# Router logits on the tensor engine: place in the shared schedule and shape of the matmuls

A Trainium2 kernel in raw Bass, reviewed for correctness before it was run.

## The reference

~~~python
import numpy as np
import jax
import jax.numpy as jnp
def _softmax(x, axis=-1):
    return jax.nn.softmax(x, axis=axis)
def _gelu(x):
    return jax.nn.gelu(x, approximate=True)
def _silu(x):
    return jax.nn.silu(x)
def _sigmoid(x):
    return jax.nn.sigmoid(x)
def _layernorm(x, axis=-1, eps=1e-05):
    m = jnp.mean(x, axis=axis, keepdims=True)
    v = jnp.var(x, axis=axis, keepdims=True)
    return (x - m) / jnp.sqrt(v + eps)
def _scatter_add(tgt, idx, src, axis=0):
    return tgt.at[idx].add(src)
def _segment_sum(src, seg, n):
    return jax.ops.segment_sum(src, seg, n)
kernel_name = 'mk_xattn_ffn_d1_seqx_r4_4917d7'
def setup_inputs(seed: int=0):
    np.random.seed(seed)
    _w = jnp.asarray
    def _rec_inputs():
        import jax
        import jax.numpy as jnp
        _rk = jax.random.key(seed)
        x = 7.22e-05 + 1 * jax.random.normal(jax.random.fold_in(_rk, 1), (16, 256, 256), jnp.float32)
        _lenS = 256 - jax.random.randint(jax.random.fold_in(_rk, 7), (16,), 0, max(1, 256 // 4) + 1, jnp.int32)
        _lenS2 = 256 - jax.random.randint(jax.random.fold_in(_rk, 8), (16,), 0, max(1, 256 // 4) + 1, jnp.int32)
        _ctx_768P = jax.random.normal(jax.random.fold_in(_rk, 11), (16, 16, 192), jnp.float32)
        _ctx_768c = jax.random.dirichlet(jax.random.fold_in(_rk, 511), 0.3 * jnp.ones((16,), jnp.float32), (16, 256))
        _ctx_768t = jnp.einsum('bsk,bkd->bsd', _ctx_768c, _ctx_768P)
        _ctx_768t = _ctx_768t * jax.lax.rsqrt(jnp.mean(jnp.square(_ctx_768t)) + 1e-12) * 0.953939
        ctx_768 = -0.000191848 + 0.999787 * (_ctx_768t + 0.3 * jax.random.normal(jax.random.fold_in(_rk, 611), (16, 256, 192), jnp.float32))
        return (x, ctx_768)
    x, ctx_768 = _rec_inputs()
    def _L0_xattn_setup():
        import jax, jax.numpy as jnp
        import numpy as np
        HEADS = 16
        DIM_HEAD = 64
        QUERY_DIM = 256
        CONTEXT_DIM = 192
        INNER = HEADS * DIM_HEAD
        SCALE = DIM_HEAD ** (-0.5)
        key = jax.random.key(seed)
        ks = jax.random.split(key, 7)
        B, Sq, Skv = (4, 512, 512)
        x = jax.random.normal(ks[0], (B, Sq, QUERY_DIM), dtype=jnp.float32)
        context = jax.random.normal(ks[1], (B, Skv, CONTEXT_DIM), dtype=jnp.float32)
        w_q = jax.random.normal(ks[2], (QUERY_DIM, INNER), dtype=jnp.float32) / np.sqrt(QUERY_DIM)
        w_k = jax.random.normal(ks[3], (CONTEXT_DIM, INNER), dtype=jnp.float32) / np.sqrt(CONTEXT_DIM)
        w_v = jax.random.normal(ks[4], (CONTEXT_DIM, INNER), dtype=jnp.float32) / np.sqrt(CONTEXT_DIM)
        w_o = jax.random.normal(ks[5], (INNER, QUERY_DIM), dtype=jnp.float32) / np.sqrt(INNER)
        b_o = jax.random.normal(ks[6], (QUERY_DIM,), dtype=jnp.float32) * 0.02
        return {'x': x, 'context': context, 'w_q': w_q, 'w_k': w_k, 'w_v': w_v, 'w_o': w_o, 'b_o': b_o}
    _L0_xattn_all = _L0_xattn_setup()
    _L0_xattn_in = {k: v for k, v in _L0_xattn_all.items() if k in ('w_q', 'w_k', 'w_v', 'w_o', 'b_o')}
    del _L0_xattn_all
    def _L0_ffn_setup():
        import math
        import jax, jax.numpy as jnp
        import numpy as np
        D_MODEL = 256
        D_HIDDEN = 1024
        N_EXPERTS = 8
        TOP_K = 2
        CAPACITY_FACTOR = 1.25
        key = jax.random.key(seed)
        ks = jax.random.split(key, 8)
        s = 0.02
        x = jax.random.normal(ks[0], (4, 512, D_MODEL), dtype=jnp.float32)
        router_w = jax.random.normal(ks[1], (D_MODEL, N_EXPERTS), dtype=jnp.float32) * s
        router_b = jnp.zeros((N_EXPERTS,), dtype=jnp.float32)
        w1 = jax.random.normal(ks[2], (N_EXPERTS, D_MODEL, D_HIDDEN), dtype=jnp.float32) * s
        b1 = jnp.zeros((N_EXPERTS, D_HIDDEN), dtype=jnp.float32)
        w2 = jax.random.normal(ks[3], (N_EXPERTS, D_HIDDEN, D_MODEL), dtype=jnp.float32) * s
        b2 = jnp.zeros((N_EXPERTS, D_MODEL), dtype=jnp.float32)
        return {'x': x, 'router_w': router_w, 'router_b': router_b, 'w1': w1, 'b1': b1, 'w2': w2, 'b2': b2}
    _L0_ffn_all = _L0_ffn_setup()
    _L0_ffn_in = {k: v for k, v in _L0_ffn_all.items() if k in ('router_w', 'router_b', 'w1', 'b1', 'w2', 'b2')}
    del _L0_ffn_all
    return {'x': x, 'ctx_768': ctx_768, 'L0_xattn_w_q': _L0_xattn_in['w_q'], 'L0_xattn_w_k': _L0_xattn_in['w_k'], 'L0_xattn_w_v': _L0_xattn_in['w_v'], 'L0_xattn_w_o': _L0_xattn_in['w_o'], 'L0_xattn_b_o': _L0_xattn_in['b_o'], 'L0_ffn_router_w': _L0_ffn_in['router_w'], 'L0_ffn_router_b': _L0_ffn_in['router_b'], 'L0_ffn_w1': _L0_ffn_in['w1'], 'L0_ffn_b1': _L0_ffn_in['b1'], 'L0_ffn_w2': _L0_ffn_in['w2'], 'L0_ffn_b2': _L0_ffn_in['b2']}
def reference(x, ctx_768, L0_xattn_w_q, L0_xattn_w_k, L0_xattn_w_v, L0_xattn_w_o, L0_xattn_b_o, L0_ffn_router_w, L0_ffn_router_b, L0_ffn_w1, L0_ffn_b1, L0_ffn_w2, L0_ffn_b2):
    import jax
    import jax.numpy as jnp
    def _L0_xattn_ref(x, context, w_q, w_k, w_v, w_o, b_o):
        import jax, jax.numpy as jnp
        import numpy as np
        HEADS = 16
        DIM_HEAD = 64
        QUERY_DIM = 256
        CONTEXT_DIM = 192
        INNER = HEADS * DIM_HEAD
        SCALE = DIM_HEAD ** (-0.5)
        B, Sq, _ = x.shape
        Skv = context.shape[1]
        q = (x @ w_q).reshape(B, Sq, HEADS, DIM_HEAD).transpose(0, 2, 1, 3)
        k = (context @ w_k).reshape(B, Skv, HEADS, DIM_HEAD).transpose(0, 2, 1, 3)
        v = (context @ w_v).reshape(B, Skv, HEADS, DIM_HEAD).transpose(0, 2, 1, 3)
        sim = jnp.einsum('bhid,bhjd->bhij', q, k) * SCALE
        attn = jax.nn.softmax(sim, axis=-1)
        out = jnp.einsum('bhij,bhjd->bhid', attn, v)
        out = out.transpose(0, 2, 1, 3).reshape(B, Sq, INNER)
        return out @ w_o + b_o
    def _L0_ffn_ref(x, router_w, router_b, w1, b1, w2, b2):
        import math
        import jax, jax.numpy as jnp
        import numpy as np
        D_MODEL = 256
        D_HIDDEN = 1024
        N_EXPERTS = 8
        TOP_K = 2
        CAPACITY_FACTOR = 1.25
        B, T, D = x.shape
        N = B * T
        E = N_EXPERTS
        capacity = max(1, math.ceil(N / E * CAPACITY_FACTOR))
        x_flat = x.reshape(N, D)
        logits = x_flat.astype(jnp.float32) @ router_w + router_b
        gates = jax.nn.softmax(logits, axis=-1)
        _, topk_idx = jax.lax.top_k(gates, TOP_K)
        expert_mask = jax.nn.one_hot(topk_idx, E, dtype=jnp.int32).sum(1)
        pos = jnp.cumsum(expert_mask, axis=0) - 1
        expert_mask = expert_mask * (pos < capacity)
        valid = expert_mask > 0
        pos_c = jnp.where(valid, pos, capacity)
        e_idx = jnp.broadcast_to(jnp.arange(E), (N, E))
        dispatched = x_flat[:, None, :] * valid[:, :, None].astype(x.dtype)
        buf = jnp.zeros((E, capacity + 1, D), x.dtype).at[e_idx.ravel(), pos_c.ravel()].add(dispatched.reshape(N * E, D))
        buf = buf[:, :capacity]
        h = jax.nn.gelu(jnp.einsum('ecd,edh->ech', buf, w1) + b1[:, None, :], approximate=False)
        out = jnp.einsum('ech,ehd->ecd', h, w2) + b2[:, None, :]
        pos_g = jnp.minimum(pos_c, capacity - 1)
        gathered = out[e_idx, pos_g]
        weights = (gates * valid).astype(x.dtype)
        y = jnp.einsum('ned,ne->nd', gathered, weights)
        return y.reshape(B, T, D)
    x = x + _L0_xattn_ref(_layernorm(x, axis=-1), ctx_768, L0_xattn_w_q, L0_xattn_w_k, L0_xattn_w_v, L0_xattn_w_o, L0_xattn_b_o)
    x = x + _L0_ffn_ref(_layernorm(x, axis=-1), L0_ffn_router_w, L0_ffn_router_b, L0_ffn_w1, L0_ffn_b1, L0_ffn_w2, L0_ffn_b2)
    return x
_drawn_inputs = setup_inputs
def setup_inputs(seed=0):
    import zlib
    import numpy as np
    out = dict(_drawn_inputs(seed))
    spreads = {'L0_ffn_router_b': (0.0, 0.522), 'L0_ffn_b1': (0.0, 0.8), 'L0_ffn_b2': (0.0, 0.451)}
    factors = {'L0_xattn_b_o': 3.004, 'L0_ffn_w1': 2.932, 'L0_ffn_w2': 2.731}
    for name, (base, spread) in spreads.items():
        noise = np.random.default_rng([zlib.crc32(name.encode()), seed]).standard_normal(out[name].shape)
        drawn = base * np.exp(spread * noise) if base else spread * noise
        out[name] = jnp.asarray(drawn.astype(out[name].dtype))
    for name, factor in factors.items():
        out[name] = (out[name] * factor).astype(out[name].dtype)
    return out
~~~

## The kernel before

This version passed the check below.

Parts that the change does not touch are left out, as marked.

~~~python
from contextlib import ExitStack
import concourse.bass as bass
from concourse import mybir
F32 = mybir.dt.float32
F32R = mybir.dt.float32r
BF16 = mybir.dt.bfloat16
I32 = mybir.dt.int32
ALU = mybir.AluOpType
ACT = mybir.ActivationFunctionType
AX = mybir.AxisListType
P = 128
B, S, D = 16, 256, 256
CD = 192
HD = 64
INNER = 1024
PAIRS = INNER // P
ST = S // P
DC = D // P
NE, HID = 8, 1024
HC = HID // P
N = B * S
CAP = -(-N * 5 // (NE * 4))
ET = CAP // P
EPS = 1e-5
SCALE = HD ** -0.5
BIG = 65536.0
ID, GATE = D, D + 1
ROW = D + 1 + NE
HALF = CAP // 2
PERIODS = B * PAIRS // 2
PER_B = PAIRS // 2
UNITS = 4
XRING = 4
TURNS = -(-ET // 2)
TURN_AFTER = (3, 5, 7)
WSPLITS = 4
SPLITS = [(0, 0, 256), (1, 0, 256), (0, 256, 512), (1, 256, 512), (0, 512, 1024), (1, 512, 1024)]
VSPLITS = [(2, 0, 512), (2, 512, 1024), (3, 0, 512), (3, 512, 1024)]
assert CAP == ET * P and CAP % 2 == 0 and HALF <= 512
def timeline():
    def steps(names, n):
        return [(name, n) for name in names.split()]
    xt, q, k = "xt xt_hi xt_lo", "q q_hi q_lo", "k k_hi k_lo"
    half = ("inv0 norm0 norm1", "inv1 norm2 norm3")
    pv = "pv a_hi a_lo"
    out = steps("ln1_stats ln1_root ctx ln1", 0) + steps("split_hi split_lo", 0) + steps("split_hi split_lo", 1)
    out += [("warm", 28), *steps(xt, 0), ("warm", 8)]
    out += steps("split_hi split_lo", 2) + steps("split_hi split_lo", 3) + steps(q, 0) + steps(k, 0)
    out += [*steps("q q_hi", 1), ("vsplit", 0), ("ctx", 1), *steps("scores max0 max1 exp0", 0), ("q_lo", 1),
            *steps("max2 max3", 0), ("split_hi", 4), *steps(k, 1), ("exp1", 0), ("split_lo", 4),
            *steps("exp2 exp3 v v_sb", 0), ("split_hi", 5), *steps(half[0], 0)]
    for m in range(1, PERIODS - 2):
        b, r = divmod(m, PER_B)
        out += steps("scores max0 max1 exp0 exp1", m)
        if r == 1 and 3 <= b:
            out += [("rank", b - 3)]
        if r == 1 and 2 <= b:
            out += [("x2add", ST * (b - 2) + 1)]
        out += [("split_lo", 5)] if m == 1 else []
        out += steps("max2 max3", m)
        out += steps(pv, m - 2) if m >= 2 else []
        if 3 <= b:
            out += {0: [("bias", b - 3)], 2: [("slot", b - 3)]}.get(r, [])
        if r == 1 and 2 <= b:
            out += steps("ln2_stats ln2_root", b - 2) + steps(q, m + 1) + steps(half[1], m - 1)
        else:
            out += steps(half[1], m - 1) + (steps("ln1_stats ln1_root", 1) if m == 1 else []) + steps(q, m + 1)
        if 3 <= b:
            out += {0: [("shift", b - 3)], 2: [("keys", b - 3)]}.get(r, [])
        out += steps("turn0 copy0", m - 1) + [("exp2", m)] + steps(k, m + 1) + steps(half[0], m)
        out += steps("turn1 copy1", m - 1) + steps("exp3 v", m)
        if r == 0 and b + 1 < B:
            out += [("ctx", b + 1)]
        out += {1: [("vsplit", 1)], 2: [("ln1", 1), ("constants", 0)], 3: [("residual", 0), ("residual", 1)],
                4: [("vsplit", 2)], 5: [("vsplit", 3)]}.get(m, [])
        if 3 <= b:
            out += {0: steps("gate_exp gate", b - 3), 3: steps("pick scatter", b - 3)}.get(r, [])
        if r == 1 and 2 <= b:
            out += [("ln2", b - 2)]
        if r == 3 and b + 2 < B:
            out += [("ln1", b + 2), ("residual", b + 2)]
        out += [*steps("turn2 copy2", m - 1), ("v_sb", m)]
        if r == (1 if b else 2) and b + 1 < B:
            out += steps(xt, b + 1)
        if r == 2 and 2 <= b:
            out += steps("x2t x2t_sb", b - 2)
        if r == 2 and b + 2 < B:
            out += steps("ln1_stats ln1_root", b + 2)
        if r == 2 and 1 <= b:
            out += steps("o x2add", ST * (b - 1))
        if r == 0 and 2 <= b:
            out += [("o", ST * (b - 2) + 1)]
        if r == 3 and 2 <= b:
            out += [("logits", b - 2)]
        out += steps("turn3 copy3", m - 1)
        if r == 1 and 3 <= b:
            out += [("pos", b - 3)]
    c, d, e, m = B - 3, B - 2, B - 1, PERIODS - 2
    out += [*steps("scores max0 max1 exp0 exp1 max2 max3", m), *steps(pv, m - 2), ("slot", c - 1),
            *steps(half[1], m - 1), *steps(q, m + 1), ("keys", c - 1), *steps("turn0 copy0", m - 1), ("exp2", m),
            *steps(k, m + 1), *steps("x2t x2t_sb", c), *steps(half[0], m), *steps("turn1 copy1", m - 1),
            *steps("exp3 v", m), *steps("logits bias shift", c), *steps(half[1], m), *steps("turn2 copy2", m - 1),
            ("v_sb", m), *steps("o", ST * d), *steps("gate_exp gate", c), ("w_hi", 0), ("w_hi", 1),
            ("x2add", ST * d), ("rank", c), *steps("turn3 copy3", m - 1)]
    m += 1
    out += [("w_lo", 0), ("w_lo", 1), *steps("scores max0 max1 exp0 exp1 max2 max3", m), ("pv", m - 2), ("pos", c),
            ("a_hi", m - 2), *steps("turn0 copy0", m - 1), ("exp2", m), *steps("pick scatter", c - 1),
            ("a_lo", m - 2), *steps("turn1 copy1", m - 1), ("exp3", m), *steps(half[0], m),
            *steps("turn2 copy2", m - 1), *steps("turn3 copy3", m - 1), *steps("v v_sb", m), *steps("slot keys", c),
            *steps("turn0 copy0", m), *steps("turn1 copy1", m), *steps(half[1], m), ("o", ST * d + 1),
            ("pick", c), ("x2add", ST * d + 1), *steps("ln2_stats ln2_root", d), *steps(pv, m - 1),
            *steps("turn2 copy2", m), *steps("turn3 copy3", m), *steps(pv, m), ("ln2", d),
            ("w_hi", 2), ("w_hi", 3), *steps("o x2add", ST * e), *steps("o x2add", ST * e + 1),
            *steps("ln2_stats ln2_root", e), ("scatter", c), *steps("x2t x2t_sb logits", d), ("warm", 14),
            *steps("bias shift gate_exp gate", d), ("ln2", e), ("rank", d), *steps("x2t x2t_sb", e),
            *steps("pos slot keys", d), ("logits", e), ("warm", 18), *steps("bias shift gate_exp", e),
            *steps("pick scatter", d), *steps("gate rank pos slot keys pick scatter", e),
            ("w_lo", 2), ("w_lo", 3), ("warm", 90)]
    assert len(set(out)) == len(out)
    return out
def w_piece(w, cut):
    n = w.shape[1] // (WSPLITS // 2)
    return w[:, cut * n:(cut + 1) * n, :]
TIMELINE = timeline()
WORK_BANKS = 3
TURN_BANK = (4, 0, 1, 4)
WORKS = [(s, n) for s, n in TIMELINE if s in ("xt", "q", "k", "v", "pv", "o", "x2t", "logits", "pos")]
WORK_READ = {"xt": "xt_lo", "q": "q_lo", "k": "k_lo", "v": "v_sb", "pv": "a_lo", "o": "x2", "x2t": "x2t_sb",
             "logits": "biased", "pos": "slots"}
def build(nc, x, ctxt, wq, wk, wv, wo, bo, rw, rb, w1, b1, w2, b2, out):
    es = ExitStack()
    with es:
        sems = {}
        def sem(name):
            if name not in sems:
                sems[name] = es.enter_context(nc.semaphore("s_" + name))
            return sems[name]
        def sb(stack, name, shape, dt=F32):
            return stack.enter_context(nc.sbuf_tensor(name, [P, *shape], dt))
        psum = es.enter_context(nc.psum_tensor("psum", [P, 8, 512], F32))
        table = nc.dram_tensor("slot_table", [NE * CAP, ROW], F32, kind="Internal").ap()
        ident = sb(es, "ident", [P])
        b1t = sb(es, "b1t", [NE, HC])
        first = ExitStack()
        wqh, wql = (sb(first, n, [DC, INNER], F32R) for n in ("wqh", "wql"))
        wkh, wkl = (sb(first, n, [2, INNER], F32R) for n in ("wkh", "wkl"))
        wvh, wvl = (sb(first, n, [2, INNER], F32R) for n in ("wvh", "wvl"))
        rest = ExitStack()
        woh, wol = (sb(rest, n, [PAIRS, D], F32R) for n in ("woh", "wol"))
        xin = sb(rest, "xin", [XRING, ST, D])
        xn = sb(rest, "xn", [ST, D])
        xth, xtl = (sb(rest, n, [2, DC, S], F32R) for n in ("xth", "xtl"))
        c0 = sb(rest, "c0", [2, S])
        c1 = sb(rest, "c1", [2, S])
        c0h, c0l = (sb(rest, n, [2, S], F32R) for n in ("c0h", "c0l"))
        c1s = sb(rest, "c1s", [2, S], F32R)
        c1t = sb(rest, "c1t", [S], F32R)
        qh, ql = (sb(rest, n, [2, 2, S], F32R) for n in ("qh", "ql"))
        kh, kl = (sb(rest, n, [2, 2, S], F32R) for n in ("kh", "kl"))
        v = sb(rest, "v", [2, ST, INNER])
        prob = sb(rest, "prob", [2, UNITS, ST, S])
        probt = sb(rest, "probt", [2, UNITS, ST, S])
        early = ExitStack()
        sb(early, "before_wo", [PAIRS, S])
        wo_raw = sb(early, "wo_raw", [2, PAIRS // 2, D])
        sb(early, "before_blank", [PAIRS, S])
        blank = sb(early, "blank", [ET, ROW])
        early.close()
        ah, al = (sb(rest, n, [2, PAIRS, S], F32R) for n in ("ah", "al"))
        x2 = sb(rest, "x2", [2, ST, D])
        row = sb(rest, "row", [3, ST, ROW])
        x2t = sb(rest, "x2t", [DC, S])
        bo_all = sb(rest, "bo_all", [D])
        rwt = sb(rest, "rwt", [DC, NE])
        rb_all = sb(rest, "rb_all", [NE])
        upto = sb(rest, "upto", [P], BF16)
        ones = sb(rest, "ones", [P], BF16)
        lower = sb(rest, "lower", [NE, NE])
        slot0i = sb(rest, "slot0i", [NE], I32)
        slot0 = sb(rest, "slot0", [NE])
        toki = sb(rest, "toki", [ST], I32)
        tok = sb(rest, "tok", [ST])
        dumpi = sb(rest, "dumpi", [ET], I32)
        negmax = sb(rest, "negmax", [2, UNITS, ST])
        total = sb(rest, "total", [2, UNITS, ST])
        invtot = sb(rest, "invtot", [2, UNITS, ST])
        stats = sb(rest, "stats", [ST, 6])
        mean_var = {n: sb(rest, n + "_mean_var", [ST, 2]) for n in ("ln1", "ln2")}
        rstd = {n: sb(rest, n + "_rstd", [ST]) for n in ("ln1", "ln2")}
        shifted, newton, power = (sb(rest, n, [ST]) for n in ("shifted", "newton", "power"))
        logit, lexp, gates = (sb(rest, n, [ST, NE]) for n in ("logit", "lexp", "gates"))
        lmax, lsum, linv = (sb(rest, n, [ST]) for n in ("lmax", "lsum", "linv"))
        above, equal = (sb(rest, n, [ST, NE, NE]) for n in ("above", "equal"))
        rank, slot, valid, lowkey, highkey = (sb(rest, n, [ST, NE])
                                              for n in ("rank", "slot", "valid", "lowkey", "highkey"))
        chosen = sb(rest, "chosen", [ST, NE], BF16)
        before = sb(rest, "before", [NE], BF16)
        pick, same = (sb(rest, n, [2, ST]) for n in ("pick", "same"))
        picki = sb(rest, "picki", [3, 2, ST], I32)
        rest.close()
        first.close()
        late = es.enter_context(ExitStack())
        w1r, w2r = sb(late, "w1r", [DC, HID]), sb(late, "w2r", [HC, D])
        w1h, w1l, w2h, w2l = [], [], [], []
        for r in range(2):
            w1h.append(sb(late, f"w1h{r}", [DC, HID], F32R))
            w1l.append(sb(late, f"w1l{r}", [DC, HID], F32R))
            w2h.append(sb(late, f"w2h{r}", [HC, D], F32R))
            w2l.append(sb(late, f"w2l{r}", [HC, D], F32R))
        hidh, hidl = (sb(late, n, [HC, CAP], F32R) for n in ("hidh", "hidl"))
        hid = sb(late, "hid", [2, CAP])
        bufh, bufl = (sb(late, n, [2, DC, CAP], F32R) for n in ("bufh", "bufl"))
        rows = sb(late, "rows", [2, ET, ROW])
        rowi = sb(late, "rowi", [2, ET], I32)
        y = sb(late, "y", [2, ET, D])
        b2_all = sb(late, "b2_all", [NE, D])
        flat = lambda t: t.rearrange("p a b s -> p (a b s)") if len(t.shape) == 4 else t
        raw = [flat(v[:, 0, 0, 0:512]), flat(v[:, 0, 1, 0:512]), flat(v[:, 0, 0, 512:1024]),
               flat(v[:, 0, 1, 512:1024]), flat(probt[:, 1, 0:2, :, :]), flat(v[:, 1, 0, :])]
        vraw = [flat(prob[:, 1, 0:2, :, :]), flat(v[:, 1, 1, :])]
        def piece(which, lo, hi, place):
            if which == 3:
                half, part = lo // 512, slice(lo // P, hi // P)
                return wo_raw[:, half, :, :], woh[:, part, :], wol[:, part, :]
            return (place.rearrange("p (k n) -> p k n", k=2), (wqh, wkh, wvh)[which][:, :, lo:hi],
# ... lines 226 to 245 left out
        def _(sp):
# ... lines 247 to 251 left out
            def load_ctx(b):
                if b >= 2:
                    sp.wait_ge(sem("ctx"), b - 1)
                cols = slice(b * S, (b + 1) * S)
                sp.dma_start(c0[:, b % 2, :], ctxt[0:P, cols]).then_inc(sem(f"ctx_in{b % 2}"), 16)
                for h in range(2):
                    sp.dma_start(c1[h * HD:(h + 1) * HD, b % 2, :], ctxt[P:CD, cols])\
                      .then_inc(sem(f"ctx_in{b % 2}"), 16)
            def load_piece(which, lo, hi, dst, done):
# ... lines 261 to 265 left out
                else:
                    sp.dma_start(dst[:, 0, :], w[0:P, lo:hi]).then_inc(sem(done), 16)
                    for h in range(2):
                        sp.dma_start(dst[h * HD:(h + 1) * HD, 1, :], w[P:CD, lo:hi]).then_inc(sem(done), 16)
            def load_split(at):
                load_piece(*SPLITS[at], pieces(at)[0], f"w_in{at}")
# ... lines 272 to 289 left out
            sp.dma_start(rb_all[:, :], rb.partition_broadcast(P)).then_inc(sem("const_in"), 16)
            sp.dma_start(rwt[:, :, :], rw.rearrange("(k p) n -> p k n", p=P)).then_inc(sem("const_in"), 16)
            sp.dma_start(b1t[:, :, :], b1).then_inc(sem("b1_in"), 16)
            load_ctx(2)
# ... lines 294 to 342 left out
        def _(pool):
# ... lines 344 to 357 left out
            def ctx(b):
                p = b % 2
                pool.wait_ge(sem(f"ctx_in{p}"), 48 * (b // 2 + 1))
                if b >= 2:
                    pool.wait_ge(sem("k"), 4 * (b - 1))
                    pool.wait_ge(sem("v"), 4 * (b - 1))
                link(pool.tensor_copy(c1s[0:HD, p, :], c1[0:HD, p, :]))
                link(pool.tensor_copy(c1t[HD:P, :], c1[HD:P, p, :]))
                link(pool.tensor_copy(c0h[:, p, :], c0[:, p, :]))
                link(pool.tensor_tensor(c1s[HD:P, p, :], c1[HD:P, p, :], c1t[HD:P, :].bitcast(F32), ALU.subtract))
                link_as("ctx", pool.tensor_tensor(c0l[:, p, :], c0[:, p, :], c0h[:, p, :].bitcast(F32),
                                                  ALU.subtract))
# ... lines 370 to 451 left out
                    pool.wait_ge(sem("y"), ET * e + s + 1)
                    pool.indirect_dma_start(
                        out=out_rows, out_offset=bass.IndirectOffsetOnAxis(ap=rowi[:, e % 2, s:s + 1], axis=0),
                        in_=y[:, e % 2, s, :], in_offset=None, bounds_check=N + CAP - 1, oob_is_err=True,
                        compute_op=ALU.add).then_inc(sem("added"), 16)
        @block.tensor
        def _(pe):
            work = {w: n for n, w in enumerate(WORKS)}
            def bank(stage, n):
                at = work[stage, n]
                if at >= WORK_BANKS:
                    s, m = WORKS[at - WORK_BANKS]
                    pe.wait_ge(sem(WORK_READ[s]), m + 1)
                return psum[:, 5 + at % WORK_BANKS, :]
            def products(dst, terms):
                for j, (lhs, rhs) in enumerate(terms):
                    mm = pe.matmul(dst, lhs, rhs, start=(j == 0), stop=(j == len(terms) - 1))
                return mm
            def warm(at):
                for j in range(at):
                    pe.transpose(psum[:, 4, j % 4 * P:(j % 4 + 1) * P], ident[:, :], ident[:, :])
            def xt(b):
                dst = bank("xt", b)
                pe.wait_ge(sem("ln1"), b + 1)
                for k in range(DC):
                    for t in range(ST):
                        mm = pe.transpose(dst[:, k * S + t * P:k * S + (t + 1) * P],
                                          xn[:, t, k * P:(k + 1) * P], ident[:, :])
                mm.then_inc(sem("xt"), 1)
            def q(n):
                b, dst = n // 4, bank("q", n)
                pe.wait_ge(sem("xt_lo"), b + 1)
                if n <= 2:
                    pe.wait_ge(sem("split_lo"), 2 * n + 1)
                for cc in range(2):
                    cols = slice((n % 4 * 2 + cc) * P, (n % 4 * 2 + cc + 1) * P)
                    mm = products(dst[:, cc * S:(cc + 1) * S],
                                  [(w[:, k, cols], a[:, b % 2, k, :]) for k in range(DC)
                                   for w, a in ((wqh, xth), (wqh, xtl), (wql, xth))])
                mm.then_inc(sem("q"), 1)
            def k(n):
                b, dst = n // 4, bank("k", n)
                pe.wait_ge(sem("ctx"), b + 1)
                if n <= 2:
                    pe.wait_ge(sem("split_lo"), 2 * n + 2)
                for cc in range(2):
                    cols = slice((n % 4 * 2 + cc) * P, (n % 4 * 2 + cc + 1) * P)
                    mm = products(dst[:, cc * S:(cc + 1) * S],
                                  [(wkh[:, 0, cols], c0h[:, b % 2, :]), (wkh[:, 0, cols], c0l[:, b % 2, :]),
                                   (wkl[:, 0, cols], c0h[:, b % 2, :]), (wkh[:, 1, cols], c1s[:, b % 2, :]),
                                   (wkl[:, 1, cols], c1s[:, b % 2, :])])
                mm.then_inc(sem("k"), 1)
            def v_(n):
                b, half, t = n // 4, n % 4 // 2, n % 2
                dst = bank("v", n)
                pe.wait_ge(sem("ctx"), b + 1)
                if n in (0, 2):
                    pe.wait_ge(sem("vsplit"), 1 if n == 0 else 2)
                cols, tt = slice(half * 512, half * 512 + 512), slice(t * P, (t + 1) * P)
                products(dst, [(c0h[:, b % 2, tt], wvh[:, 0, cols]), (c0l[:, b % 2, tt], wvh[:, 0, cols]),
                               (c0h[:, b % 2, tt], wvl[:, 0, cols]), (c1s[:, b % 2, tt], wvh[:, 1, cols]),
                               (c1s[:, b % 2, tt], wvl[:, 1, cols])]).then_inc(sem("v"), 1)
            def scores(m):
                pe.wait_ge(sem("q_lo"), m + 1)
                pe.wait_ge(sem("k_lo"), m + 1)
                terms = ((qh, kh), (qh, kl), (ql, kh))
                if m >= 2:
                    pe.wait_ge(sem("probt"), UNITS * (m - 2) + 3)
                for cc in range(2):
                    if m >= 1:
                        pe.wait_ge(sem("exp"), UNITS * (m - 1) + 2 * (cc + 1))
                    for qb in range(ST):
                        cols = slice(qb * P, (qb + 1) * P)
                        for j, (a, w) in enumerate(terms):
                            for h in range(2):
                                r = slice(h * HD, (h + 1) * HD)
                                mm = pe.matmul(psum[:, 2 * cc + h, qb * S:(qb + 1) * S], a[r, m % 2, cc, cols],
                                               w[r, m % 2, cc, :], start=(j == 0), stop=(j == len(terms) - 1))
                                if qb == ST - 1 and j == len(terms) - 1:
                                    mm.then_inc(sem("scores"), 1)
            def turn(m, u):
                if u == 0 and m >= 1:
                    pe.wait_ge(sem("probt"), UNITS * m)
                if u in (1, 2) and m + 1 < PERIODS:
                    pe.wait_ge(sem("exp"), UNITS * (m + 1) + u)
                if u == 3:
                    pe.wait_ge(sem("probt"), UNITS * m + 1)
                pe.wait_ge(sem("norm"), UNITS * m + u + 1)
                for qb in range(ST):
                    for kb in range(ST):
                        mm = pe.transpose(psum[:, TURN_BANK[u], kb * S + qb * P:kb * S + (qb + 1) * P],
                                          prob[:, m % 2, u, qb, kb * P:(kb + 1) * P], ident[:, :])
                mm.then_inc(sem("turn"), 1)
            def pv(m):
                b, c = divmod(2 * m, PAIRS)
                dst = bank("pv", m)
                pe.wait_ge(sem("v_sb"), 4 * b + (2 if c < PAIRS // 2 else 4))
                pe.wait_ge(sem("probt"), UNITS * (m + 1))
                for cc in range(2):
                    for kb in range(ST):
                        for h in range(2):
                            cols = slice((2 * (c + cc) + h) * HD, (2 * (c + cc) + h + 1) * HD)
                            mm = pe.matmul(dst[h * HD:(h + 1) * HD, cc * S:(cc + 1) * S], v[:, b % 2, kb, cols],
                                           probt[:, m % 2, 2 * cc + h, kb, :], start=(kb == 0), stop=(kb == ST - 1))
                mm.then_inc(sem("pv"), 1)
            def o(n):
                b, t = divmod(n, ST)
                dst, tt = bank("o", n), slice(t * P, (t + 1) * P)
                pe.wait_ge(sem("a_lo"), PER_B * (b + 1) - 1)
                if n == 0:
                    pe.wait_ge(sem("vsplit"), 4)
                for c in range(PAIRS):
                    if c == PAIRS - 2:
                        pe.wait_ge(sem("a_lo"), PER_B * (b + 1))
                    for j, (a, w) in enumerate(((ah, woh), (ah, wol), (al, woh))):
                        mm = pe.matmul(dst[:, 0:D], a[:, b % 2, c, tt], w[:, c, :], start=(c == 0 and j == 0),
                                       stop=(c == PAIRS - 1 and j == 2))
                mm.then_inc(sem("o"), 1)
            def x2t_(b):
                dst = bank("x2t", b)
                pe.wait_ge(sem("ln2"), b + 1)
                for k in range(DC):
                    for t in range(ST):
                        mm = pe.transpose(dst[:, k * S + t * P:k * S + (t + 1) * P],
                                          row[:, b % 3, t, k * P:(k + 1) * P], ident[:, :])
                mm.then_inc(sem("x2t"), 1)
            def logits(b):
                dst = bank("logits", b)
                pe.wait_ge(sem("x2t_sb"), b + 1)
                for t in range(ST):
                    mm = products(dst[:, t * NE:(t + 1) * NE],
                                  [(x2t[:, k, t * P:(t + 1) * P], rwt[:, k, :]) for k in range(DC)])
                mm.then_inc(sem("logits"), 1)
            def pos(b):
                dst = bank("pos", b)
                pe.wait_ge(sem("chosen"), b + 1)
                products(dst[:, 0:NE], [(upto[:, :], chosen[:, 0, :]), (ones[:, :], before[:, :])])
                products(dst[:, NE:2 * NE], [(upto[:, :], chosen[:, 1, :]), (ones[:, :], chosen[:, 0, :]),
                                             (ones[:, :], before[:, :])]).then_inc(sem("pos"), 1)
            pe.wait_ge(sem("ident"), 1)
            steps = dict(warm=warm, xt=xt, q=q, k=k, v=v_, scores=scores, pv=pv, o=o, x2t=x2t_, logits=logits, pos=pos,
                         turn0=lambda m: turn(m, 0), turn1=lambda m: turn(m, 1), turn2=lambda m: turn(m, 2),
                         turn3=lambda m: turn(m, 3))
            for stage, n in TIMELINE:
                if stage in steps:
                    steps[stage](n)
            def turn_rows(e, u):
                rows_ready(pe, e, u)
                at = TURNS * e + u
                if at >= 2:
                    pe.wait_ge(sem("buf_lo"), at - 1)
                for s in range(2 * u, min(2 * u + 2, ET)):
                    for kk in range(DC):
                        col = (s - 2 * u) * D + kk * P
                        mm = pe.transpose(psum[:, 6 + at % 2, col:col + P],
                                          rows[:, e % 2, s, kk * P:(kk + 1) * P], ident[:, :])
                mm.then_inc(sem("turn_rows"), 1)
            def up(e):
                r = e % 2
                pe.wait_ge(sem("buf_lo"), TURNS * (e + 1) - (e == 0))
                pe.wait_ge(sem("wsplit_lo"), WSPLITS * e + WSPLITS // 2)
                for j in range(HC):
                    at = HC * e + j
                    if at >= 2:
                        pe.wait_ge(sem("gelu"), at - 1)
                    cols = slice(j * P, (j + 1) * P)
                    for half in range(2):
                        hs = slice(half * HALF, (half + 1) * HALF)
                        if at == 0 and half == 1:
                            pe.wait_ge(sem("buf_lo"), TURNS)
                        mm = products(psum[:, 2 * (at % 2) + half, 0:HALF],
                                      [(w[:, kk, cols], a[:, r, kk, hs]) for kk in range(DC)
                                       for w, a in ((w1h[r], bufh), (w1h[r], bufl), (w1l[r], bufh))])
                    mm.then_inc(sem("up"), 1)
                    if e + 1 < NE and j in TURN_AFTER:
                        turn_rows(e + 1, TURN_AFTER.index(j))
            def down(e):
                r = e % 2
                pe.wait_ge(sem("wsplit_lo"), WSPLITS * (e + 1))
                for s in range(ET):
                    at = ET * e + s
                    if at >= 2:
                        pe.wait_ge(sem("y"), at - 1)
                    ss = slice(s * P, (s + 1) * P)
                    dst = psum[:, 4 + at % 2, 0:D]
                    for j in range(HC):
                        if s == 0:
                            pe.wait_ge(sem("hid_lo"), HC * e + j + 1)
                        for m, (a, w) in enumerate(((hidh, w2h[r]), (hidh, w2l[r]), (hidl, w2h[r]))):
                            mm = pe.matmul(dst, a[:, j, ss], w[:, j, :], start=(j == 0 and m == 0),
                                           stop=(j == HC - 1 and m == 2))
                    mm.then_inc(sem("down"), 1)
            pe.wait_ge(sem("slots"), B)
            for u in range(TURNS):
                turn_rows(0, u)
            for e in range(NE):
                up(e)
                down(e)
        @block.scalar
        def _(act):
            copy = lambda dst, src, **kw: act.activation(dst, src, ACT.Copy, **kw)
            def work_bank(stage, n):
                return psum[:, 5 + WORKS.index((stage, n)) % WORK_BANKS, :]
            def split(w):
                act.wait_ge(sem(f"w_in{w}"), 48 if SPLITS[w][0] in (1, 2) else 16)
                whole, head, _ = pieces(w)
                copy(head, whole).then_inc(sem("split_hi"), 1)
            def xt(b):
                act.wait_ge(sem("xt"), b + 1)
                if b >= 2:
                    act.wait_ge(sem("q"), 4 * (b - 1))
                copy(xth[:, b % 2, :, :], work_bank("xt", b).rearrange("p (k s) -> p k s", k=DC))\
                    .then_inc(sem("xt_hi"), 1)
            def q(n):
                act.wait_ge(sem("q"), n + 1)
                if n >= 2:
                    act.wait_ge(sem("scores"), 4 * (n - 1))
                copy(qh[:, n % 2, :, :], work_bank("q", n).rearrange("p (c s) -> p c s", c=2), scale=SCALE)\
                    .then_inc(sem("q_hi"), 1)
            def k(n):
                act.wait_ge(sem("k"), n + 1)
                if n >= 2:
                    act.wait_ge(sem("scores"), 4 * (n - 1))
                copy(kh[:, n % 2, :, :], work_bank("k", n).rearrange("p (c s) -> p c s", c=2))\
                    .then_inc(sem("k_hi"), 1)
            def v_(n):
                b, half, t = n // 4, n % 4 // 2, n % 2
                act.wait_ge(sem("v"), n + 1)
                if n <= 4:
                    act.wait_ge(sem("split_lo"), (1, 2, 3, 4, 6)[n])
                if n == 5:
                    act.wait_ge(sem("vsplit"), 2)
                if b >= 2:
                    act.wait_ge(sem("pv"), PER_B * (b - 1))
                copy(v[:, b % 2, t, half * 512:half * 512 + 512], work_bank("v", n)).then_inc(sem("v_sb"), 1)
            def exps(m, u):
                act.wait_ge(sem("max"), UNITS * m + u + 1)
                if m == 1 and u == 0:
                    act.wait_ge(sem("vsplit"), 1)
                if m >= 2:
                    act.wait_ge(sem("turn"), UNITS * (m - 2) + u + 1)
                for qb in range(ST):
                    last = act.activation(prob[:, m % 2, u, qb, :], psum[:, u, qb * S:(qb + 1) * S], ACT.Exp,
                                          bias=negmax[:, m % 2, u, qb:qb + 1],
                                          accum_out=total[:, m % 2, u, qb:qb + 1])
                last.then_inc(sem("exp"), 1)
            def turn(m, u):
                act.wait_ge(sem("turn"), UNITS * m + u + 1)
                if m == 1 and u == 0:
                    act.wait_ge(sem("split_lo"), 5)
                if m >= 2:
                    act.wait_ge(sem("pv"), m - 1)
                copy(probt[:, m % 2, u, :, :], psum[:, TURN_BANK[u], :].rearrange("p (k s) -> p k s", k=ST))\
                    .then_inc(sem("probt"), 1)
            def pv(m):
                b, c = divmod(2 * m, PAIRS)
                act.wait_ge(sem("pv"), m + 1)
                if m == PER_B:
                    act.wait_ge(sem("vsplit"), 4)
                if b >= 2:
                    act.wait_ge(sem("o"), ST * (b - 1))
                copy(ah[:, b % 2, c:c + 2, :], work_bank("pv", m).rearrange("p (c s) -> p c s", c=2))\
                    .then_inc(sem("a_hi"), 1)
            def x2t_(b):
                act.wait_ge(sem("x2t"), b + 1)
                if b >= 1:
                    act.wait_ge(sem("logits"), b)
                copy(x2t[:, :, :], work_bank("x2t", b).rearrange("p (k s) -> p k s", k=DC))\
                    .then_inc(sem("x2t_sb"), 1)
            def gate(b):
# ... lines 722 to 744 left out
            def turn_rows(e, u):
                at, s0, s1 = TURNS * e + u, 2 * u, min(2 * u + 2, ET)
                act.wait_ge(sem("turn_rows"), at + 1)
                if e >= 2:
                    act.wait_ge(sem("up"), HC * (e - 1))
                src = psum[:, 6 + at % 2, :].rearrange("p (s k c) -> p k s c", k=DC, c=P)
                for kk in range(DC):
                    last = copy(bufh[:, e % 2, kk, s0 * P:s1 * P].rearrange("p (s c) -> p s c", c=P),
                                src[:, kk, 0:s1 - s0, :])
# ... lines 754 to 772 left out
        def _(dve):
# ... lines 774 to 808 left out
            def xt(b):
                dve.wait_ge(sem("xt_hi"), b + 1)
                rest_of(xtl[:, b % 2, :, :], work_bank("xt", b).rearrange("p (k s) -> p k s", k=DC),
                        xth[:, b % 2, :, :]).then_inc(sem("xt_lo"), 1)
            def q(n):
# ... lines 814 to 859 left out
            def bias(b):
                dve.wait_ge(sem("logits"), b + 1)
                if b == 0:
                    dve.wait_ge(sem("const_in"), 48)
                dve.tensor_tensor(logit[:, :, :], work_bank("logits", b)[:, 0:ST * NE]
                                  .rearrange("p (t e) -> p t e", t=ST),
                                  rb_all[:, :].unsqueeze(1).to_broadcast([P, ST, NE]), ALU.add)\
# ... lines 867 to 933 left out
            def turn_rows(e, u):
                at, s0, s1 = TURNS * e + u, 2 * u, min(2 * u + 2, ET)
                dve.wait_ge(sem("buf_hi"), at + 1)
                src = psum[:, 6 + at % 2, :].rearrange("p (s k c) -> p k s c", k=DC, c=P)
                for kk in range(DC):
                    part = lambda a: a[:, e % 2, kk, s0 * P:s1 * P].rearrange("p (s c) -> p s c", c=P)
                    last = rest_of(part(bufl), src[:, kk, 0:s1 - s0, :], part(bufh))
# ... lines 941 to 976 left out
def kernel(x, ctx_768, L0_xattn_w_q, L0_xattn_w_k, L0_xattn_w_v, L0_xattn_w_o, L0_xattn_b_o,
# ... lines 978 to 991 left out
    for name, a in ins.items():
        a = np.ascontiguousarray(a)
        arrays[f"in_{name}"] = a
        args.append(nc.dram_tensor(f"in_{name}", a.shape, F32, kind="ExternalInput").ap())
    args.append(nc.dram_tensor("out_rows", (N + CAP, D), F32, kind="ExternalOutput").ap())
# ... lines 997 to 1000 left out
~~~

## The change

The router logits of a batch are issued earlier in the fourth period of each later batch, right after that period's `pv`, so that they fill the tensor engine while the scores are being exponentiated. Each 128-token logits product is also cut into two 64-row products that write PSUM partitions 0–63 and 64–127, so the two halves use different column groups of the array. The numbers, the bank rotation rule and the consumers of the logits stay as they were.

~~~diff
--- before.py
+++ after.py
@@ -58,8 +58,10 @@
             out += [("x2add", ST * (b - 2) + 1)]
         out += [("split_lo", 5)] if m == 1 else []
         out += steps("max2 max3", m)
         out += steps(pv, m - 2) if m >= 2 else []
+        if r == 3 and 2 <= b:
+            out += [("logits", b - 2)]
         if 3 <= b:
             out += {0: [("bias", b - 3)], 2: [("slot", b - 3)]}.get(r, [])
         if r == 1 and 2 <= b:
             out += steps("ln2_stats ln2_root", b - 2) + steps(q, m + 1) + steps(half[1], m - 1)
@@ -89,10 +91,8 @@
         if r == 2 and 1 <= b:
             out += steps("o x2add", ST * (b - 1))
         if r == 0 and 2 <= b:
             out += [("o", ST * (b - 2) + 1)]
-        if r == 3 and 2 <= b:
-            out += [("logits", b - 2)]
         out += steps("turn3 copy3", m - 1)
         if r == 1 and 3 <= b:
             out += [("pos", b - 3)]
     c, d, e, m = B - 3, B - 2, B - 1, PERIODS - 2
@@ -578,10 +578,13 @@
             def logits(b):
                 dst = bank("logits", b)
                 pe.wait_ge(sem("x2t_sb"), b + 1)
                 for t in range(ST):
-                    mm = products(dst[:, t * NE:(t + 1) * NE],
-                                  [(x2t[:, k, t * P:(t + 1) * P], rwt[:, k, :]) for k in range(DC)])
+                    for k in range(DC):
+                        for h in range(2):
+                            r = slice(h * HD, (h + 1) * HD)
+                            mm = pe.matmul(dst[r, t * NE:(t + 1) * NE], x2t[:, k, t * P + h * HD:t * P + (h + 1) * HD],
+                                           rwt[:, k, :], start=(k == 0), stop=(k == DC - 1))
                 mm.then_inc(sem("logits"), 1)
             def pos(b):
                 dst = bank("pos", b)
                 pe.wait_ge(sem("chosen"), b + 1)
~~~

## The check

The check is the build for the chip, then a run in the instruction-level simulator with its race detector on. The run must end, and the outputs must be finite and agree with the reference within bounds. The ways it can end:

A. it passes
B. a data race: two accesses to the same memory (SBUF, PSUM or DRAM) that nothing orders, a PSUM bank conflict among them
C. a semaphore race: a wait that different increments can meet, or an increment or clear that is not ordered with a wait and can change what the wait sees
D. deadlock or hang: instructions wait on each other for ever, whether the build finds the cycle, the simulator stops, or the run times out
E. NaN or inf turns up in an output or on the way
F. wrong values: finite, but they differ from the reference by more than the check allows
G. a read of memory that was never written or still holds another tile's data, or an access out of bounds
H. the build refuses the kernel: no space, an operand or instruction that the hardware rules do not allow, or a check of the builder such as low-precision accumulation
I. the chip stops the program with an error

## The review, before the run

**Shape of the new matmuls.** The stationary operand is `x2t[:, k, t * P + h * HD:t * P + (h + 1) * HD]`, with K=128 and M=64. The moving operand is `rwt[:, k, :]` with N=8, and the output is `dst[r, t * NE:(t + 1) * NE]`. The output start partitions 0 and 64 are legal column tiles, and `pv` already writes `dst[h * HD:(h + 1) * HD, ...]` with M=64. Token `t * P + h * HD + i` lands on partition `h * HD + i`, as before.

**Accumulation flags.** For each `t`, both halves start at `k == 0` and stop at `k == DC - 1`. The two open groups lie in different quadrants, and the Trainium skill's "PSUM — Partial Sum Buffer" page clears written-bits per bank and quadrant. The `t = 1` starts clear bits of finished `t = 0` columns, but not their data. This is safe.

**Completion.** `mm.then_inc(sem("logits"), 1)` sits on the last of eight matmuls in one in-order queue. There is still one increment per batch. This is safe.

**Inputs.** `pe.wait_ge(sem("x2t_sb"), b + 1)` is kept. `x2t` and `x2t_sb` run in the r=2 period, before the new place. The rewrite of `x2t` waits on `logits >= b`. This is safe.

**PSUM bank rotation.** This is the place to trust least. `WORKS` is derived from `TIMELINE`, so moving `logits` renumbers the works that it moves past. `bank` makes the work at position `at` wait for the reader of position `at - WORK_BANKS`, with three banks.

Take the first moved case: b=2, r=3, m=11, `logits(0)`.

- The r=2 period ends with works `v(10), x2t(0), o(2)`.
- The works of period 11 are now `pv(9), logits(0), q(12), k(12), v(11)`.
- `logits(0)` waits on `x2t_sb >= 1`, the reader of `x2t(0)`. This is met.
- `q(12)` waits on `x2 >= 3`, the reader of `o(2)`, whose `x2add` is in period 10. This is met.
- `k(12)` waits on `a_lo >= 10`, and `a_lo(9)` comes earlier in period 11. This is met.
- `v(11)` is three works after `logits(0)`. `WORK_READ["logits"]` is `"biased"`, so PE waits on `biased >= 1` before `v(11)`.

`biased` comes from `bias(0)` on the vector engine, and `bias` did not move. `{0: [("bias", b - 3)], ...}` places `bias(0)` at b=3, r=0, m=12. Ahead of it in that period stand `scores max0 max1 exp0 exp1`, `max2 max3` and `pv(10)` with its `a_lo`.

The row maxima read the score banks, so `max0(12)` needs `scores(12)`. `scores(12)` is a PE step in period 12, and PE runs `for stage, n in TIMELINE` in order. It therefore cannot issue before `v(11)`.

The cycle is: PE at `v(11)` waits for `bias(0)`. The vector engine reaches `bias(0)` only after `max0(12)`. `max0(12)` waits for `scores(12)`, which is queued behind `v(11)` on PE. The vector engine's loop body is not shown, but every visible stage follows the shared `TIMELINE`.

In the old order, `logits(0)` came after `v(11)`, and the next works were `pv(10), q(13), k(13)`. The one that waited on `biased` was `k(13)`, which the schedule puts after `bias(0)` in period 12. The old slot was what made three banks sufficient.

**Other checks.** `timeline()` asserts only that steps are unique, so nothing in the visible code rejects this order. `work_bank` uses the same `WORKS`, so readers and writers agree on banks. The hand-written tail is unchanged. No semaphore gains or loses an increment, and the arithmetic per logit is the same.

The first blocked point is in period 11 of 64, before any expert work. A race would have to show before every engine has stopped, and none was found.

A 2%, B 2%, C 1%, D 92%, E 0%, F 1%, G 1%, H 1%, I 0%.

Forecast: D

## The result

The version deadlocked.

~~~text
DeadlockException: Deadlock detected!
simulate(): machine quiescent with 15 timeline(s) still parked — deadlock:
  core 0 I-113: parked on SemWait { wait: SyncWait { sync_type: semaphore, id: 122, ant_name: Some("s_x2"), wait_mode: sem_ge_imm, wait_value: Some(4), wait_reg: None }, receive_overhead_ns: 0 }
  core 0 I-11671: parked on SemWait { wait: SyncWait { sync_type: semaphore, id: 163, ant_name: Some("s_turn"), wait_mode: sem_ge_imm, wait_value: Some(43), wait_reg: None }, receive_overhead_ns: 4 }
  core 0 I-14711: parked on SemWait { wait: SyncWait { sync_type: semaphore, id: 160, ant_name: Some("s_scores"), wait_mode: sem_ge_imm, wait_value: Some(49), wait_reg: None }, receive_overhead_ns: 7 }
  core 0 I-14713: parked on DeviceAcquire { device: Engine { engine: DVE, component: WAIT_STAGE }, role: OTHER, parts: DeviceParts { mask: 65535, mode: 0 } }
  core 0 I-14715: parked on DeviceAcquire { device: Engine { engine: DVE, component: WAIT_STAGE }, role: OTHER, parts: DeviceParts { mask: 65535, mode: 0 } }
  core 0 I-14717: parked on DeviceAcquire { device: Engine { engine: DVE, component: WAIT_STAGE }, role: OTHER, parts: DeviceParts { mask: 65535, mode: 0 } }
  core 0 I-14719: parked on DeviceAcquire { device: Engine { engine: DVE, component: WAIT_STAGE }, role: OTHER, parts: DeviceParts { mask: 65535, mode: 0 } }
  core 0 I-14721: parked on DeviceAcquire { device: Engine { engine: DVE, component: WAIT_STAGE }, role: OTHER, parts: DeviceParts { mask: 65535, mode: 0 } }
  core 0 I-2759: parked on SemWait { wait: SyncWait { sync_type: semaphore, id: 172, ant_name: Some("s_biased"), wait_mode: sem_ge_imm, wait_value: Some(1), wait_reg: None }, receive_overhead_ns: 12 }
  core 0 I-478: parked on SemWait { wait: SyncWait { sync_type: semaphore, id: 149, ant_name: Some("s_v"), wait_mode: sem_ge_imm, wait_value: Some(12), wait_reg: None }, receive_overhead_ns: 35 }
  core 0 I-480: parked on DeviceAcquire { device: Engine { engine: Pool, component: WAIT_STAGE }, role: OTHER, parts: DeviceParts { mask: 65535, mode: 0 } }
  core 0 I-482: parked on DeviceAcquire { device: Engine { engine: Pool, component: WAIT_STAGE }, role: OTHER, parts: DeviceParts { mask: 65535, mode: 0 } }
  core 0 I-484: parked on DeviceAcquire { device: Engine { engine: Pool, component: WAIT_STAGE }, role: OTHER, parts: DeviceParts { mask: 65535, mode: 0 } }
  core 0 I-486: parked on DeviceAcquire { device: Engine { engine: Pool, component: WAIT_STAGE }, role: OTHER, parts: DeviceParts { mask: 65535, mode: 0 } }
[cut]
~~~

## The repair

A later version passed the same check. Against the failing version:

~~~diff
--- before.py
+++ after.py
@@ -56,19 +56,21 @@
             out += [("rank", b - 3)]
         if r == 1 and 2 <= b:
             out += [("x2add", ST * (b - 2) + 1)]
         out += [("split_lo", 5)] if m == 1 else []
         out += steps("max2 max3", m)
         out += steps(pv, m - 2) if m >= 2 else []
         if r == 3 and 2 <= b:
             out += [("logits", b - 2)]
         if 3 <= b:
-            out += {0: [("bias", b - 3)], 2: [("slot", b - 3)]}.get(r, [])
+            out += {2: [("slot", b - 3)]}.get(r, [])
+        if r == 3 and 2 <= b:
+            out += [("bias", b - 2)]
         if r == 1 and 2 <= b:
             out += steps("ln2_stats ln2_root", b - 2) + steps(q, m + 1) + steps(half[1], m - 1)
         else:
             out += steps(half[1], m - 1) + (steps("ln1_stats ln1_root", 1) if m == 1 else []) + steps(q, m + 1)
         if 3 <= b:
             out += {0: [("shift", b - 3)], 2: [("keys", b - 3)]}.get(r, [])
         out += steps("turn0 copy0", m - 1) + [("exp2", m)] + steps(k, m + 1) + steps(half[0], m)
         out += steps("turn1 copy1", m - 1) + steps("exp3 v", m)
         if r == 0 and b + 1 < B:
~~~

## Why

The fault is the new place of `out += [("logits", b - 2)]`, taken together with the unmoved entry `{0: [("bias", b - 3)], 2: [("slot", b - 3)]}`. `WORKS` is filtered from `TIMELINE`. In `bank`, the work at position `at` waits for the reader of the work three places earlier: `s, m = WORKS[at - WORK_BANKS]`. Moving `logits` therefore changes which work has to wait for `biased`.

The first moved case is m=11 (b=2, r=3). The works of period 11 become `pv(9), logits(0), q(12), k(12), v(11)`. The work three places after `logits(0)` is `v(11)`, so the tensor engine waits there for `biased >= 1`. The only producer is `bias(0)`, which sits at b=3, r=0, that is m=12.

In code order the steps are:

- Period 11: `logits(0)`, `q(12)`, `k(12)`, then `v(11)` on the tensor engine (the waiter), then `turn2(10)`.
- Period 12: `scores(12)` on the tensor engine, `max0(12)`, and later `bias(0)` (the holder).

The tensor engine stops at `v(11)` until `bias(0)` has run. The vector engine has `max0(12)` ahead of `bias(0)`, and `max0(12)` needs `scores(12)`. That step is queued behind `v(11)`. The cycle is closed.

The message agrees with this, count by count:

- `s_biased` with `wait_value: Some(1)` is the wait made for `logits(0)`, since `bank` waits for `m + 1`.
- `s_scores` with 49: each `scores(m)` gives four increments, so twelve calls give 48 and the 49th needs `scores(12)`. Five more instructions stand in the DVE `WAIT_STAGE`.
- `s_turn` with 43: four per m, so 43 is `turn(10, 2)`, which stands after `v(11)`. The scalar engine's `copy2(10)` waits for it.
- `s_v` with 12: the twelfth increment is `v(11)` itself. `ctx(4)` on Pool waits for `4 * (b - 1)`, which is 12.
- `s_x2` with 4: the fourth `x2add` is placed in period 13, so this wait follows from the stall.

In the old order `logits(0)` came after `v(11)`. The next works were `pv(10), q(13), k(13)`, so `k(13)` carried the wait. `bias(0)` stands before `k(13)` in period 12, and nothing it needs lies behind that step.

The repair removes `bias` from the r=0 entry and adds `out += [("bias", b - 2)]` under `if r == 3 and 2 <= b:`, shortly after `logits`. `bias(0)` now runs in period 11, ahead of `max0(12)`. The waits shown for it are on `logits(0)`, which the tensor engine has already issued, and on the `const_in` loads, which do not depend on `v(11)`. So `v(11)` is released. The old entry covered b=3 to 15 and the new one b=2 to 14 (the loop ends at m=61, r=1). Both give `bias(0)` to `bias(12)`, and the tail still does batch 13 onward.

This cures the cycle, because the producer now precedes the wait in every engine's order. The `slot` entry is only rewritten. The repair leaves the early `logits` and the 64-row matmuls in place, and that version passed, so the matmul split had no part in the failure.

The body of the vector engine is partly left out. That it follows `TIMELINE`, that the 49 belongs to `max0(12)` and that the 43 belongs to `copy2(10)` is inferred from the values, which fit exactly. Undoing the move alone, with the split kept, is not run.

## On a chip

A chip would very likely hang too, because the cycle lies in the program's own semaphore waits and in-order engine streams. The Trainium skill's "Debugging Trainium Hangs" page names an unsatisfiable set of semaphore waits as a cause of kernel hangs. This rests on that page and the code; it was not run on a chip.

## The review in hindsight

The review was right, in the letter and in the mechanism. The deciding step was to write out the works around the moved entry as a list and step three places on: "`v(11)` is three works after `logits(0)`". It then looked up where `biased` is produced and found that `bias` had not moved.

It closed the loop by ordering `max0(12)`, `scores(12)` and `v(11)`, and it compared the old order, where `k(13)` carried the wait after `bias(0)`. That comparison explains why the earlier version passed with the same three banks.

It marked its main assumption, that the hidden vector engine loop follows `TIMELINE`. The waits on `s_biased` at 1 and `s_scores` at 49 bear it out. No real flaw shows.

## What to carry to other kernels

When buffers rotate in an order derived from a schedule, moving one step past others shifts buffer waits onto different steps. List the uses around the moved step, find which one now waits for its reader, and check that the reader comes before that wait in every engine's order, with nothing it needs queued behind the waiter. When a producer is moved earlier, look at whether the step that frees its buffer has to move with it.
